# A change to a kernel

A Trainium2 kernel in raw Bass. Each change is traced through the code before it is run; then its result is given, and at the end why.

## The inputs

From the reference program:

~~~python
kernel_name = 'mk_seq_preln_d1_jaxref_r8_f6f91c'
~~~

The reference program's inputs, by name, type and shape:

~~~text
L0_attn_x: float32 [16, 256, 128]
L0_attn_Wd_q_w: float32 [128, 64]
L0_attn_Wd_q_b: float32 [64]
L0_attn_Wu_q_w: float32 [64, 128]
L0_attn_Wu_q_b: float32 [128]
L0_attn_Wq_r_w: float32 [64, 128]
L0_attn_Wq_r_b: float32 [128]
L0_attn_Wk_r_w: float32 [128, 128]
L0_attn_Wk_r_b: float32 [128]
L0_attn_Wd_kv_w: float32 [128, 64]
L0_attn_Wd_kv_b: float32 [64]
L0_attn_Wu_k_w: float32 [64, 128]
L0_attn_Wu_k_b: float32 [128]
L0_attn_Wu_v_w: float32 [64, 128]
L0_attn_Wu_v_b: float32 [128]
L0_attn_Wo_w: float32 [128, 128]
L0_attn_Wo_b: float32 [128]
L0_ffn_gate_w: float32 [128, 24]
L0_ffn_gate_b: float32 [24]
L0_ffn_w1: float32 [24, 128, 512]
L0_ffn_b1: float32 [24, 512]
L0_ffn_w2: float32 [24, 512, 128]
L0_ffn_b2: float32 [24, 128]
~~~

## The kernel

This version passes the check below. Parts that the changes do not touch are left out, as marked.

~~~python
from contextlib import ExitStack
import numpy as np
import concourse.bass as bass
from concourse import mybir
F32 = mybir.dt.float32
BF16 = mybir.dt.bfloat16
U32 = mybir.dt.uint32
I32 = mybir.dt.int32
ALU = mybir.AluOpType
ACT = mybir.ActivationFunctionType
AX = mybir.AxisListType
P = 128
NB, S, D = 16, 256, 128
H, HD = 16, 8
DQ = 64
NE, DF, TOPK = 24, 512, 2
FC = DF // P
QT = S // P
T = NB * S
NT = T // P
NG = 4
NQ = H // NG
NP = 3
QW = NG * HD
KR = NP * NP * HD
SCALE = float(H + 2 * DQ) ** -0.5
EPS = 1e-5
REG = T + P
ROWW = D + 4
TILES = (TOPK * T + NE * (P - 1)) // P
UNROLL, SLOTS = 8, 8
TILES = -(-TILES // UNROLL) * UNROLL
CHUNK = 4
PADR = 1 + QT
PLAN = 13
C_ID, C_TRI, C_ONE = 0, P, 2 * P
C_COS = 3 * P
C_SIN = C_COS + 2 * S
C_EXP = C_SIN + 2 * S
C_BASE = C_EXP + NE
C_PART = C_BASE + NE
C_PAD = C_PART + 1
NCONST = C_PAD + 1
W_D = 0
W_U = W_D + P
W_KR = W_U + 5 * P
W_O = W_KR + 2 * P
W_G = W_O + P
W_B1 = W_G + NE
W_B = W_B1 + NE * FC
NW = W_B + 7
R_V, R_O, R_G = 0, P, 2 * P
NR = R_G + NE
def by_dimension():
    return np.arange(D).reshape(H, HD).T.reshape(-1)
def by_half():
    return np.arange(D).reshape(H // 8, NG, 2, HD).transpose(0, 2, 1, 3).reshape(-1)
# ... lines 58 to 78 left out
def result_rows():
    p, t, k = np.ogrid[0:P, 0:NT, 0:TOPK]
    return (TOPK * (P * t + p) + k).astype(np.uint32).reshape(P, NT * TOPK)
def build(nc, x_in, w_in, r_in, b2_in, w1_in, w2_in, c_in, rows_in, out):
    with ExitStack() as ctx:
        def sb(name, shape, dt=F32):
            return ctx.enter_context(nc.sbuf_tensor(name, shape, dt))
        def ps(name, shape):
            return ctx.enter_context(nc.psum_tensor(name, shape, F32))
        def sem(name):
            return ctx.enter_context(nc.semaphore(name))
        dispatched = nc.dram_tensor("dispatched", ((NE + 1) * REG, ROWW), F32, kind="Internal").ap()
        parts_out = nc.dram_tensor("parts_out", (2, NP, D * S), BF16, kind="Internal").ap()
        results = nc.dram_tensor("results", (TOPK * T, D), F32, kind="Internal").ap()
# ... lines 93 to 140 left out
        argf = sb("argf", [P, QT, TOPK])
        oh = sb("oh", [P, QT * TOPK, NE])
        chosen = sb("chosen", [P, QT, NE], BF16)
        rk = [sb(f"rk{i}", [P, QT + 1, NE]) for i in range(2)]
        ohrk = sb("ohrk", [P, QT * TOPK, NE])
        posf = sb("posf", [P, QT * TOPK])
        pos = sb("pos", [P, QT * TOPK], U32)
        count = sb("count", [P, 3, NE])
        counti = sb("counti", [P, NE], I32)
        past = sb("past", [P, 2, NE])
        place_ = sb("place_", [P, 4])
        table = sb("table", [1, 2, P], I32)
        ends = sb("ends", [1, NE], I32)
        padt = qkp[:, :, :, :].rearrange("p z i s -> p (z i s)")[:, 0:2 * PADR * ROWW].bitcast(F32).rearrange("p (k w) -> p k w", k=PADR)
        warm = sb("warm", [P, 1])
        gates = sb("gates", [P, NT, TOPK])
        gtmp = sb("gtmp", [P, 2, NT])
        tin = [sb(f"tin{i}", [P, ROWW]) for i in range(SLOTS)]
        ridx = [sb(f"ridx{i}", [P, 1], U32) for i in range(SLOTS)]
        tT = [turn1[:, 0:P], turn2[:, 0:P]]
        w1s = [vm[i // 2][:, :, :, :].rearrange("p t j f -> p (t j f)")[:, i % 2 * (DF + D):(i % 2 + 1) * (DF + D)]
               for i in range(4)]
        hT = [pr[i][:, :, 0, 0:P] for i in range(2)]
        yo = [sb(f"yo{i}", [P, D]) for i in range(SLOTS)]
        s1 = [ps(f"s1_{i}", [P, QT, S]) for i in range(2)]
# ... lines 166 to 173 left out
        lead_banks = [pa, *(bank[:, :, :].rearrange("p t s -> p (t s)") for bank in s2)]
        def own_columns(i, first):
            v = vm[i][:, :, :, :]
            return bass.AP(tensor=v.tensor, offset=v.offset + first,
                           ap=[v.ap[0], [NG * 2 * QW, QT * NQ], [2 * QW + HD, NG], [1, HD]])
        ident = consts[:, C_ID:C_ID + P]
        mturn = pm[0:NP * NG, 0:S]
        IN_USE = 2 * H * S // DF
        SPREAD = 16 * (NP + 1)
# ... lines 183 to 192 left out
        stored_parts, spread_in, neg_st = sem("stored_parts"), sem("spread_in"), sem("neg_st")
        s2_full, exp_done, pv_full, norm_st = sem("s2_full"), sem("exp_done"), sem("pv_full"), sem("norm_st")
        ln1_st, rstd1_st, xn_done, xb_done = sem("ln1_st"), sem("rstd1_st"), sem("xn_done"), sem("xb_done")
        xT_full, xT_done, ct_full, ct_done = sem("xT_full"), sem("xT_done"), sem("ct_full"), sem("ct_done")
        r1_full, r1_done, r2_full, r2_done = sem("r1_full"), sem("r1_done"), sem("r2_full"), sem("r2_done")
        turn_st, qk_full, qk_done = sem("turn_st"), sem("qk_full"), sem("qk_done")
        v_full, vst_done, v_done = sem("v_full"), sem("vst_done"), sem("v_done")
        wo_full, x2_done, ln2_st, rstd2_st, xn2_done = sem("wo_full"), sem("x2_done"), sem("ln2_st"), sem("rstd2_st"), sem("xn2_done")
        centred, twin_done, xc_done = sem("centred"), sem("twin_done"), sem("xc_done")
        x2T_full, x2T_done, gate_full, sc_done = sem("x2T_full"), sem("x2T_done"), sem("gate_full"), sem("sc_done")
        top_st, chosen_done, rank_full, rank_done = sem("top_st"), sem("chosen_done"), sem("rank_full"), sem("rank_done")
        pos_st, idx_done, sent = sem("pos_st"), sem("idx_done"), sem("sent")
        plan_st, table_full, table_done, pads_out, ends_done = sem("plan_st"), sem("table_full"), sem("table_done"), sem("pads_out"), sem("ends_done")
        gate_st, gexp_done = sem("gate_st"), sem("gexp_done")
        tile_in = [sem(f"tile_in{i}") for i in range(SLOTS)]
        tile_out = [sem(f"tile_out{i}") for i in range(SLOTS)]
        tT_full, tT_done, ridx_done, w1_done = sem("tT_full"), sem("tT_done"), sem("ridx_done"), sem("w1_done")
        h_full, gelu_done, y_full, y_done = sem("h_full"), sem("gelu_done"), sem("y_full"), sem("y_done")
        back = [sem(f"back{i}") for i in range(NT // CHUNK)]
        weighed, summed, stored = sem("weighed"), sem("summed"), sem("stored")
        final = [sem(f"final{i}") for i in range(2)]
        def wait(eng, s, value):
            if isinstance(value, int) and value <= 0:
                return
            eng.wait_ge(s, value)
        def known_count(eng, value):
            return value if isinstance(value, int) else eng.compute_val(value)
        def wait_apart(eng, s, value):
            if isinstance(value, int):
                wait(eng, s, value)
                return
            value = known_count(eng, value)
            eng.wait_ge(ld_c, 16)
            eng.wait_ge(s, value)
        def pipeline(eng, step):
            step(0, 0)
            step(1, 1)
            with eng.Fori(0, (NB - 6) // 2) as i:
                for odd in range(2):
                    step(i * 2 + (2 + odd), odd)
            for b in range(NB - 4, NB + 2):
                step(b, b % 2)
        def tile_pipeline(eng, step):
            turns = TILES // UNROLL
            for k in range(UNROLL):
# ... lines 238 to 243 left out
        def chunk(c):
            n = CHUNK * TOPK * D
            return w1[:, :, :].rearrange("p e f -> p (e f)")[:, c * n:(c + 1) * n].rearrange("p (t k d) -> p t k d", t=CHUNK, k=TOPK)
        class Tile:
            def __init__(self, turn, k, ahead):
                self.n = turn * UNROLL + (k + ahead)
                self.round, self.slot = turn * (UNROLL // SLOTS) + (k + ahead) // SLOTS, (k + ahead) % SLOTS
                self.pair = self.slot % 2
                self.real = not isinstance(self.n, int) or 0 <= self.n < TILES
        def expert_of(eng, tile):
            return eng.value_load(table[0:1, 0, bass.ds(tile.n, 1)], min_val=0, max_val=NE - 1)
        class Held:
            def __init__(self, b):
                known = isinstance(b, int)
                self.attend, self.lead, self.project, self.normalise = (not known or b + i < NB for i in range(4))
                self.route, self.send = (not known or 0 <= b - i < NB for i in (1, 2))
        def leading(b, s, q):
            return (b, s, q + 2) if q < 2 else (b + 1, 1 - s, q - 2)
        def turning(b, s, q):
            return (b, s, q + 1) if q < NQ - 1 else (b + 1, 1 - s, 0)
        SP_PADS = NE // 2
        def pad(eng, first, last):
            eng.wait_ge(ends_done, 1)
            with eng.Fori(0, (last - first) // 4) as i:
                for k in range(4):
                    end = eng.value_load(ends[0:1, bass.ds(i * 4 + (first + k), 1)], min_val=0, max_val=NE * REG - PADR * P)
                    eng.dma_start(dispatched[bass.ds(end, PADR * P), :].rearrange("(p k) w -> p k w", p=P),
                                  padt).then_inc(pads_out, 16)
        block = ctx.enter_context(nc.Block())
        @block.sync
        def _(sp):
            xv = x_in.rearrange("p (t d) -> p t d", t=NT)
            sp.dma_start(x_all[:, 0:2 * QT, :], xv[:, 0:2 * QT, :]).then_inc(ld_x0, 16)
            sp.dma_start(consts[:, 0:C_COS], c_in[:, 0:C_COS]).then_inc(ld_id, 16)
            sp.dma_start(wts[:, 0:W_O], w_in[:, 0:W_O]).then_inc(ld_w, 16)
            sp.dma_start(wts[:, W_O:NW], w_in[:, W_O:NW]).then_inc(ld_w, 16)
            sp.dma_start(consts[:, C_COS:NCONST], c_in[:, C_COS:NCONST]).then_inc(ld_c, 16)
            sp.dma_start(brow[:, :], r_in.partition_broadcast(P)).then_inc(ld_r, 16)
            sp.dma_start(x_all[:, 2 * QT:NT, :], xv[:, 2 * QT:NT, :]).then_inc(ld_x, 16)
            sp.dma_start(rows[:, :, :], rows_in.rearrange("p (t k) -> p t k", t=NT)).then_inc(ld_x, 16)
            w1v = w1_in.rearrange("p (e f) -> p e f", e=NE)
            w2v = w2_in.rearrange("p (e c d) -> p e c d", e=NE, c=FC)
            def store_parts(m):
                done, read = known_count(sp, m + 1), known_count(sp, m * SPREAD)
                wait(sp, part3_done, done)
                wait(sp, spread_in, read)
                sp.dma_start(parts_out.rearrange("z i (p s) -> p (z i) s", s=S),
                             qkp[:, :, :, :].rearrange("p z i s -> p (z i) s")).then_inc(stored_parts, 16)
# ... lines 292 to 302 left out
            def add_maxima(m, s, j):
                turned = known_count(sp, m * NQ + (j + 1))
                wait(sp, mt_done, turned)
                sp.dma_start(qrows[s][KR:KR + NP, NG * j:NG * j + NG, :], mrow[j % 2][:, :]).then_inc(max_in[j], 16)
            def step(b, s):
                held = Held(b)
                for q in range(NQ):
                    if held.lead if q == NQ - 1 else held.attend:
                        add_maxima(*turning(b, s, q))
                    if q == 0 and held.lead and not (isinstance(b, int) and b == 0):
                        spread_rows(b + 1, 1 - s)
                    if q == 1 and held.project and not (isinstance(b, int) and b < 2):
                        e = (b - 2) * (NE // (NB - 4))
                        sp.dma_start(w1[:, bass.ds(e, NE // (NB - 4)), 0:DF], w1v[:, bass.ds(e, NE // (NB - 4)), :]).then_inc(ld_w1, 16)
                    if q == 1 and isinstance(b, int) and b < 2:
                        e = slice(b * NE // 2, (b + 1) * NE // 2)
                        sp.dma_start(w1[:, e, DF:DF + D], b2_in.partition_broadcast(P).rearrange("p (e d) -> p e d", e=NE)[:, e, :]
                                     ).then_inc(ld_b2, 16)
                    if q == 1 and isinstance(b, int) and NB - 4 <= b < NB:
                        n = (NE - IN_USE) // 4
                        e = IN_USE + n * (b - (NB - 4))
                        sp.dma_start(w2[:, e:e + n, :, :], w2v[:, e:e + n, :, :]).then_inc(ld_w2, 16)
                if held.project:
                    store_parts(b + 2)
            sp.wait_ge(neg_st, 2)
            store_parts(0)
            spread_rows(0, 0)
            store_parts(1)
            add_maxima(0, 0, 0)
            spread_rows(1, 1)
            pipeline(sp, step)
            def second_weights(first, last):
                for e in range(first, last, 4):
                    sp.dma_start(w2[:, e:e + 4, :, :], w2v[:, e:e + 4, :, :]).then_inc(ld_w2, 16)
            sp.wait_ge(s2_full, NB * H)
            second_weights(0, IN_USE // 2)
            pad(sp, 0, SP_PADS)
            sp.dma_start(dispatched[NE * REG:NE * REG + P, :], padt[:, 0, :]).then_inc(pads_out, 16)
            second_weights(IN_USE // 2, IN_USE)
            sp.wait_ge(table_done, 1)
            sp.wait_ge(sent, QT * TOPK * 16 * NB)
            def step(turn, k):
                t = Tile(turn, k, 0)
                if not t.real:
                    return
                first = sp.value_load(table[0:1, 1, bass.ds(t.n, 1)], min_val=0, max_val=NE * REG)
                wait(sp, ridx_done, t.n - (SLOTS - 1))
                sp.dma_start(tin[t.slot][:, :], dispatched[bass.ds(first, P), :]).then_inc(tile_in[t.slot], 16)
            tile_pipeline(sp, step)
            for u in range(SLOTS):
# ... lines 353 to 363 left out
        def _(pe):
            def pass1(m, s, h):
                if h == 0:
                    wait(pe, spread_in, (m + 1) * SPREAD)
                wait(pe, max_done, m * H + (h - 1))
                for t in range(QT):
                    mm = nc.tensor.matmul(s1[h % 2][:, t, :], qrows[s][0:KR, h, t * P:(t + 1) * P],
                                          krows[s][0:KR, h, :], start=True, stop=True)
                mm.then_inc(s1_full, 1)
            def turn_max(m, s, j):
                wait(pe, split_done, m * NQ + (j + 1))
                wait(pe, mt_done, m * NQ + j)
                for t in range(QT):
                    mm = nc.tensor.matmul(mturn[:, t * P:(t + 1) * P], mxp[j % 2][:, t, :, :].rearrange("p i g -> p (i g)"),
                                          ident16[:, :], start=True, stop=True)
                mm.then_inc(mt_full, 1)
            def pass2(b, s, h):
                if h % NG == 0:
                    wait(pe, max_in[h // NG], (b + 1) * 16)
                wait(pe, exp_done, b * H + (h - 1))
                for t in range(QT):
                    mm = nc.tensor.matmul(s2[h % 2][:, t, :], krows[s][0:KR + NP, h, t * P:(t + 1) * P],
                                          qrows[s][0:KR + NP, h, :], start=True, stop=True)
                mm.then_inc(s2_full, 1)
# ... lines 388 to 400 left out
            def x_turned(b):
                wait(pe, xn_done, b + 1)
                wait(pe, vst_done, b)
                for t in range(QT):
                    mm = nc.tensor.transpose(pb[:, t * P:(t + 1) * P], xn[:, t, :], ident)
                mm.then_inc(xT_full, 1)
            def compress(b):
                wait(pe, xT_done, b + 1)
                nc.tensor.matmul(pb[:, 0:S], wts[:, W_D:W_D + P], xnT[:, :], start=True, stop=True).then_inc(ct_full, 1)
            def rotary(b, turned, full, bank):
                wq = W_U + (1 + turned) * P
                wk = W_KR + turned * P
                nc.tensor.matmul(bank[:, 0:S], wts[:, wq:wq + P], ct[:, :], start=True, stop=True)
                nc.tensor.matmul(bank[:, S:2 * S], wts[:, wk:wk + P], xnT[:, :], start=True, stop=True).then_inc(full, 1)
            def plain(b, bank):
                nc.tensor.matmul(bank[:, 0:S], wts[:, W_U:W_U + P], ct[:, :], start=True, stop=True)
                nc.tensor.matmul(bank[:, S:2 * S], wts[:, W_U + 3 * P:W_U + 4 * P], ct[:, :], start=True, stop=True).then_inc(qk_full, 1)
            def values(b):
                for t in range(QT):
                    mm = nc.tensor.matmul(pb[:, t * P:(t + 1) * P], ct[:, t * P:(t + 1) * P],
                                          wts[:, W_U + 4 * P:W_U + 5 * P], start=True, stop=True)
                mm.then_inc(v_full, 1)
            def project_out(b):
                wait(pe, norm_st, b + 1)
                wait(pe, rank_done, b + 1)
                for t in range(QT):
                    mm = nc.tensor.matmul(pa[:, t * P:(t + 1) * P], outT[:, t * P:(t + 1) * P],
                                          wts[:, W_O:W_O + P], start=True, stop=True)
                mm.then_inc(wo_full, 1)
            def x2_turned(b, s):
                wait(pe, xn2_done, b + 1)
                for t in range(QT):
                    mm = nc.tensor.transpose(pa[:, t * P:(t + 1) * P], pay[:, t, 0, 0:D], ident)
                mm.then_inc(x2T_full, 1)
            def gate(b):
                wait(pe, x2T_done, b + 1)
                for t in range(QT):
                    mm = nc.tensor.matmul(pa[:, t * NE:(t + 1) * NE], xn2T[:, t * P:(t + 1) * P],
                                          wts[:, W_G:W_G + NE], start=True, stop=True)
                mm.then_inc(gate_full, 1)
# ... lines 441 to 449 left out
            def step(b, s):
                held = Held(b)
                for h in range(H):
                    q, g = divmod(h, NG)
                    if held.attend if q < 2 else held.lead:
                        m, ms, j = leading(b, s, q)
                        pass1(m, ms, NG * j + g)
                    if held.attend:
                        pass2(b, s, h)
                    if g == 1 and (held.lead if q == NQ - 1 else held.attend):
                        turn_max(*turning(b, s, q))
                    if held.send and (q, g) == (1, 1):
                        rank(b - 2)
                    if held.project and (q, g) == (0, 1):
                        x_turned(b + 2)
                    if g % 2 == 1:
                        if q == 0 and held.route:
                            weigh(b - 1, 1 - s, H - NG + g - 1)
                        elif q > 0 and held.attend:
                            weigh(b, s, h - NG - 1)
                    if held.project:
                        if (q, g) == (0, 2):
                            compress(b + 2)
                        elif (q, g) == (1, 1):
                            wait(pe, ct_done, b + 3)
                            rotary(b + 2, 0, r1_full, pb)
                        elif (q, g) == (2, 0):
                            wait(pe, r1_done, b + 3)
                            rotary(b + 2, 1, r2_full, pb)
                        elif (q, g) == (2, 3):
                            wait(pe, r2_done, b + 3)
                            plain(b + 2, pb)
                        elif (q, g) == (3, 1):
                            wait(pe, qk_done, b + 3)
                            values(b + 2)
                    if held.send:
                        if (q, g) == (0, 0):
                            gate(b - 2)
                    if held.route:
                        if (q, g) == (2, 2):
                            project_out(b - 1)
                        elif (q, g) == (3, 3):
                            x2_turned(b - 1, 1 - s)
# ... lines 493 to 513 left out
            pipeline(pe, step)
            pe.wait_ge(plan_st, PLAN)
            pe.wait_ge(rank_done, NB + 1)
            for i in range(2):
                mm = nc.tensor.transpose(pa[0:1, i * P:(i + 1) * P], place_[:, i:i + 1], ident)
            mm.then_inc(table_full, 1)
            pe.wait_ge(table_done, 1)
            pe.wait_ge(ld_w2, 16 * (4 + IN_USE // 4))
            def turn_tile(t):
                wait(pe, tile_in[t.slot], (t.round + 1) * 16)
                nc.tensor.transpose(tps[t.pair][:, 0:P], tin[t.slot][:, 0:D], ident).then_inc(tT_full, 1)
            def hidden(t):
                wait(pe, tT_done, t.n + 1)
                for c in range(FC):
                    mm = nc.tensor.matmul(hps[t.pair][:, :, :].rearrange("p a s -> p (a s)")[:, c * P:(c + 1) * P],
                                          w1s[t.slot % 4][:, c * P:(c + 1) * P], tT[t.pair], start=True, stop=True)
                mm.then_inc(h_full, 1)
            def result(t, e):
                wait(pe, gelu_done, t.n + 1)
                wait(pe, y_done, t.n - 1)
                for c in range(FC):
                    mm = nc.tensor.matmul(yps[t.pair][:, 0, 0:D], hT[t.pair][:, c, :],
                                          w2[:, bass.ds(e, 1), c, :].rearrange("p o d -> p (o d)"), start=(c == 0), stop=(c == FC - 1))
                mm.then_inc(y_full, 1)
# ... lines 538 to 550 left out
        def _(act):
            def exponents(b, h):
                if h % NG == 0:
                    wait(act, pv_full, b * H + (h - NG))
                wait(act, s2_full, b * H + (h + 1))
                nc.scalar.activation(pr[h // NG % 2][:, h % NG, :, :], s2[h % 2][:, :, :], ACT.Exp,
                                     scale=SCALE).then_inc(exp_done, 1)
            def take_maxima(m, j):
                wait(act, mt_full, m * NQ + (j + 1))
                if j < 2:
                    wait(act, max_in[j + 2], m * 16)
                else:
                    wait(act, max_in[j - 2], (m + 1) * 16)
                nc.scalar.copy(mrow[j % 2][:, :], mturn).then_inc(mt_done, 1)
            def first_part(b):
                wait(act, qk_done, b + 1)
                wait(act, stored_parts, b * 16)
                nc.scalar.copy(qkp[:, :, 0, :], qk[:, :].rearrange("p (z s) -> p z s", z=2)).then_inc(part1_done, 1)
            def second_part(b):
                wait(act, rest_done, b + 1)
                nc.scalar.copy(qkp[:, :, 1, :], rest[:, :].rearrange("p (z s) -> p z s", z=2)).then_inc(part2_done, 1)
            def take_xT(b):
                wait(act, xT_full, b + 1)
                nc.scalar.copy(xnT[:, :], pb[:, 0:S]).then_inc(xT_done, 1)
            def take_ct(b):
                wait(act, ct_full, b + 1)
                nc.scalar.activation(ct[:, :], pb[:, 0:S], ACT.Identity, bias=wts[:, W_B:W_B + 1]).then_inc(ct_done, 1)
            def take_weighted(b):
                wait(act, pv_full, (b + 1) * H)
                wait(act, part3_done, min(b + 3, NB) if isinstance(b, int) else b + 3)
                nc.scalar.copy(weighed_sb, pv[:, :, :]).then_inc(pv_done, 1)
            def spread_sums(b):
                wait(act, pv_done, b + 1)
                wait(act, norm_st, b)
                for j in range(NQ):
                    r = QW * (2 * (j % 2) + 1)
                    last = nc.scalar.copy(sums[QW * j:QW * (j + 1), :], weighed_sb[r:r + QW, j // 2, :])
                last.then_inc(sums_done, 1)
            def spread_weighted(b):
                wait(act, wo_full, b)
                for j in range(NQ):
                    r = 2 * QW * (j % 2)
                    last = nc.scalar.copy(outT[QW * j:QW * (j + 1), :], weighed_sb[r:r + QW, j // 2, :])
                last.then_inc(nums_done, 1)
            def take_x2T(b):
                wait(act, x2T_full, b + 1)
                nc.scalar.copy(xn2T[:, :], pa[:, 0:S]).then_inc(x2T_done, 1)
            def step(b, s):
                held = Held(b)
                for h in range(H):
                    q, g = divmod(h, NG)
                    if g == 1 and (held.lead if q == NQ - 1 else held.attend):
                        m, _, j = turning(b, s, q)
                        take_maxima(m, j)
                    if held.attend:
                        exponents(b, h)
                    if held.route and (q, g) == (3, 3) and not (isinstance(b, int) and b == NB):
                        take_x2T(b - 1)
                    if held.project:
                        if (q, g) == (0, 1):
                            wait(act, vst_done, b + 2)
                            take_xT(b + 2)
                        elif (q, g) == (0, 3):
                            take_ct(b + 2)
                        elif (q, g) == (3, 1):
                            first_part(b + 2)
                        elif (q, g) == (3, 2):
                            second_part(b + 2)
                    if held.route:
                        if (q, g) == (0, 3):
                            take_weighted(b - 1)
                            spread_sums(b - 1)
                        elif (q, g) == (1, 2):
                            spread_weighted(b - 1)
            act.wait_ge(ld_id, 16)
            nc.scalar.copy(ident16[:, :], ident).then_inc(id_done, 1)
            act.wait_ge(ld_w, 32)
            for m in range(2):
                wait(act, vst_done, m)
                take_xT(m)
                take_ct(m)
                first_part(m)
                second_part(m)
            take_maxima(0, 0)
            pipeline(act, step)
            pad(act, SP_PADS, NE)
            act.wait_ge(gate_st, 1)
            nc.scalar.activation(gtmp[:, 1, :], gtmp[:, 0, :], ACT.Exp).then_inc(gexp_done, 1)
            act.wait_ge(gexp_done, 1)
            nc.scalar.activation(warm[:, :], gtmp[:, 1, 0:1], ACT.Gelu)
            act.wait_ge(table_done, 1)
            def tile_step(turn, k):
                t = Tile(turn, k, 0)
                if not t.real:
                    return
                e = expert_of(act, t)
                wait(act, h_full, t.n + 1)
                for c in range(FC):
                    last = nc.scalar.activation(hT[t.pair][:, c, :], hps[t.pair][:, :, :].rearrange("p a s -> p (a s)")[:, c * P:(c + 1) * P],
                                                ACT.Gelu, bias=wts[:, bass.ds(e * FC + (W_B1 + c), 1)])
                last.then_inc(gelu_done, 1)
            tile_pipeline(act, tile_step)
            act.wait_ge(gate_st, 4)
            for c in range(NT // CHUNK):
                act.wait_ge(back[c], 16)
                for i in range(CHUNK):
                    t = c * CHUNK + i
                    y = chunk(c)[:, i, 1, :]
                    last = nc.scalar.activation(y, y, ACT.Copy, scale=gates[:, t, 1:2])
                last.then_inc(weighed, 1)
        @block.vector
        def _(dve):
            def maximum(m, s, j, g):
                h = NG * j + g
                wait(dve, s1_full, m * H + (h + 1))
                nc.vector.tensor_reduce(mx[j % 2][:, :, g], s1[h % 2][:, :, :], AX.X, ALU.max).then_inc(max_done, 1)
            def split_first(m, j):
                n = m * NQ + j
                wait(dve, max_done, m * H + NG * (j + 1))
                wait(dve, mt_full, n - 1)
                nc.vector.tensor_copy(mxp[j % 2][:, :, 0, :], mx[j % 2][:, :, :]).then_inc(split_st, 1)
            def split_second(m, j):
                x, xp = mx[j % 2][:, :, :], mxp[j % 2]
                wait(dve, split_st, (m * NQ + j) * 3 + 1)
                nc.vector.tensor_tensor(xp[:, :, 1, :], x, xp[:, :, 0, :], ALU.subtract).then_inc(split_st, 1)
                nc.vector.tensor_tensor(mrest[:, :, :], x, xp[:, :, 0, :], ALU.subtract).then_inc(split_st, 1)
            def split_third(m, j):
                xp = mxp[j % 2]
                wait(dve, split_st, (m * NQ + j) * 3 + 3)
                nc.vector.tensor_tensor(xp[:, :, 2, :], mrest[:, :, :], xp[:, :, 1, :], ALU.subtract).then_inc(split_done, 1)
            def split_maxima(m, j):
                split_first(m, j)
                split_second(m, j)
                split_third(m, j)
            def stats_x(first, last):
                for t in range(first, last):
                    nc.vector.bn_stats(st1[:, t, :], x_all[:, t, :]).then_inc(ln1_st, 1)
                dve.wait_ge(ln1_st, first + last)
                for t in range(first, last):
                    nc.vector.bn_aggr(mv1[:, t, :], st1[:, t, :]).then_inc(ln1_st, 1)
            def normalise_x(b):
                dve.wait_ge(rstd1_st, 2 if b < 2 else 4)
                wait(dve, xT_full, b)
                for t in range(QT):
                    last = nc.vector.tensor_scalar(xn[:, t, :], x_all[:, bass.ds(b * QT + t, 1), :].rearrange("p o d -> p (o d)"),
                                                   mv1[:, bass.ds(b * QT + t, 1), 0:1].rearrange("p o d -> p (o d)"),
                                                   rstd1[:, bass.ds(b * QT + t, 1)], ALU.subtract, ALU.mult)
                last.then_inc(xn_done, 1)
            def take_rotary(b, full, turn, col, done, free, bank):
                wait(dve, full, b + 1)
                wait(dve, turn_st, b * 2)
                if free:
                    wait(dve, qk_done, b)
                nc.vector.tensor_tensor(turn[:, :], bank[:, :], consts[:, col:col + 2 * S], ALU.mult).then_inc(done, 1)
            def take_qk(b, bank):
                wait(dve, qk_full, b + 1)
                wait(dve, turn_st, (b + 1) * 2)
                wait(dve, rest_done, b)
                nc.vector.tensor_tensor(qk[:, :], bank[:, :], turn1[:, :], ALU.add).then_inc(qk_done, 1)
            def leave(b):
                wait(dve, part1_done, b + 1)
                wait(dve, part3_done, b)
                nc.vector.tensor_tensor(rest[:, :].rearrange("p (z s) -> p z s", z=2), qk[:, :].rearrange("p (z s) -> p z s", z=2),
                                        qkp[:, :, 0, :], ALU.subtract).then_inc(rest_done, 1)
            def take_values(b):
                wait(dve, v_full, b + 1)
                wait(dve, v_done, b)
                nc.vector.tensor_tensor(vst[:, :, :], pb[:, 0:S].rearrange("p (t d) -> p t d", t=QT),
                                        brow[:, None, R_V:R_V + P].broadcast_to([P, QT, D]), ALU.add).then_inc(vst_done, 1)
            INV = 4
            def invert_sums(b, t):
                if t == 0:
                    wait(dve, sums_done, b + 1)
                some = sums[:, t * S // INV:(t + 1) * S // INV]
                nc.vector.reciprocal(some, some).then_inc(inv_st, 1)
            def normalise_out(b):
                wait(dve, nums_done, b + 1)
                wait(dve, inv_st, (b + 1) * INV)
                nc.vector.tensor_tensor(outT[:, :], outT[:, :], sums[:, :], ALU.mult).then_inc(norm_st, 1)
            def take_out(b):
                wait(dve, wo_full, b + 1)
                wait(dve, xb_done, b + 1)
                xs = x_all[:, bass.ds(b * QT, QT), :]
                nc.vector.tensor_tensor(xs, pa[:, 0:S].rearrange("p (t d) -> p t d", t=QT), xs, ALU.add).then_inc(x2_done, 1)
            def row_stats(b):
                wait_apart(dve, x2_done, b + 1)
                for t in range(QT):
                    nc.vector.bn_stats(st2[:, t, :], x_all[:, bass.ds(b * QT + t, 1), :].rearrange("p o d -> p (o d)")).then_inc(ln2_st, 1)
            def row_means(b):
                wait_apart(dve, ln2_st, b * 2 * QT + QT)
                for t in range(QT):
                    nc.vector.bn_aggr(mv2[:, t, :], st2[:, t, :]).then_inc(ln2_st, 1)
            TOP = 7
            def gate_scores(b):
                wait(dve, gate_full, b + 1)
                nc.vector.tensor_tensor(sc[:, :, :], pa[:, 0:QT * NE].rearrange("p (t e) -> p t e", t=QT),
                                        brow[:, None, R_G:R_G + NE].broadcast_to([P, QT, NE]), ALU.add).then_inc(sc_done, 1)
            def best_scores(b):
                wait_apart(dve, sc_done, b + 1)
                for t in range(QT):
                    nc.vector.max(top8[:, t, :], sc[:, t, :]).then_inc(top_st, 1)
            def best_experts(b):
                wait_apart(dve, top_st, b * TOP + 2)
                for t in range(QT):
                    nc.vector.max_index(arg8[:, t, :], top8[:, t, :], sc[:, t, :]).then_inc(top_st, 1)
                nc.vector.tensor_copy(top_all[:, bass.ds(b * QT, QT), :], top8[:, :, 0:TOPK]).then_inc(top_st, 1)
            def expert_numbers(b):
                wait(dve, top_st, b * TOP + 5)
                nc.vector.tensor_copy(argf[:, :, :], arg8[:, :, 0:TOPK]).then_inc(top_st, 1)
            def mark(b):
                wait(dve, top_st, b * TOP + 6)
                nc.vector.tensor_tensor(oh[:, :, :], argf[:, :, :].rearrange("p t k -> p (t k)")[:, :, None].broadcast_to([P, QT * TOPK, NE]),
                                        consts[:, None, C_EXP:C_EXP + NE].broadcast_to([P, QT * TOPK, NE]), ALU.is_equal).then_inc(top_st, 1)
            def mark_tokens(b):
                wait(dve, top_st, (b + 1) * TOP)
                wait(dve, rank_full, b)
                ov = oh[:, :, :].rearrange("p (t k) e -> p t k e", k=TOPK)
                nc.vector.tensor_tensor(chosen[:, :, :], ov[:, :, 0, :], ov[:, :, 1, :], ALU.add).then_inc(chosen_done, 1)
            POS = 3
            def next_rows(b, s):
                wait(dve, rank_full, b + 1)
                wait(dve, rank_done, b + 1)
                nc.vector.tensor_tensor(rk[s][:, :, :], pa[:, 0:(QT + 1) * NE].rearrange("p (t e) -> p t e", e=NE),
                                        rk[1 - s][:, QT:QT + 1, :].broadcast_to([P, QT + 1, NE]), ALU.add).then_inc(rank_done, 1)
            def choose_rows(b, s):
                wait(dve, rank_done, b + 2)
                nc.vector.tensor_tensor(ohrk[:, :, :].rearrange("p (t k) e -> p t k e", k=TOPK),
                                        oh[:, :, :].rearrange("p (t k) e -> p t k e", k=TOPK),
                                        rk[s][:, 0:QT, None, :].broadcast_to([P, QT, TOPK, NE]), ALU.mult).then_inc(pos_st, 1)
            def sum_rows(b):
                wait(dve, pos_st, b * POS + 1)
                nc.vector.tensor_reduce(posf[:, :], ohrk[:, :, :], AX.X, ALU.add).then_inc(pos_st, 1)
            def place(b):
                wait(dve, pos_st, b * POS + 2)
                nc.vector.tensor_copy(pos[:, :], posf[:, :]).then_inc(pos_st, 1)
            def make_padding():
                dve.wait_ge(stored_parts, NB * 16)
                nc.vector.memset(padt, 0.0).then_inc(pad_st, 1)
                dve.wait_ge(pad_st, 1)
                nc.vector.tensor_copy(padt[:, :, D].bitcast(U32),
                                      consts[:, C_PAD:C_PAD + 1].broadcast_to([P, PADR])).then_inc(pad_st, 1)
            def mark_ends(s):
                dve.wait_ge(pad_st, 2)
                dve.wait_ge(rank_done, NB)
                nc.vector.tensor_copy(ends[:, :], rk[s][0:1, QT, :]).then_inc(ends_done, 1)
            def step(b, s):
                held = Held(b)
                for h in range(H):
                    q, g = divmod(h, NG)
                    straight = isinstance(b, int) and b >= NB
                    if isinstance(b, int) and b == 0 and q < 2 and g == 0:
                        stats_x((10 + 3 * q) * QT, (13 + 3 * q) * QT)
                    if held.project and (q, g) == (3, 2):
                        leave(b + 2)
                    if (q, g) == (3, 0):
                        if held.project:
                            take_qk(b + 2, pb)
                        if held.route:
                            row_means(b - 1)
                    leads = held.attend if q < 2 else held.lead
                    m, ms, j = leading(b, s, q)
                    if leads:
# ... lines 813 to 815 left out
                    if held.send:
                        if (q, g) == (0, 0):
                            gate_scores(b - 2)
                        elif (q, g) == (0, 1):
                            best_scores(b - 2)
                        elif (q, g) == (0, 2):
                            best_experts(b - 2)
                        elif (q, g) == (0, 3):
                            expert_numbers(b - 2)
                        elif (q, g) == (1, 1):
                            next_rows(b - 2, s)
                            if straight:
                                if b == NB:
                                    mark_ends(s)
                                choose_rows(b - 2, s)
                                sum_rows(b - 2)
                                place(b - 2)
                        elif (q, g) == (1, 2) and not straight:
                            sum_rows(b - 2)
                    if held.project:
                        if (q, g) == (1, 2):
                            take_rotary(b + 2, r1_full, turn1, C_COS, r1_done, True, pb)
                        elif (q, g) == (2, 1):
                            take_rotary(b + 2, r2_full, turn2, C_SIN, r2_done, False, pb)
                        elif (q, g) == (3, 3):
                            take_values(b + 2)
                    if held.route:
# ... lines 843 to 849 left out
                        elif (q, g) == (2, 3):
                            take_out(b - 1)
                    if leads and g == NG - 1:
                        split_second(m, j)
                    if held.send:
                        if (q, g) == (0, 3):
                            mark(b - 2)
                        elif (q, g) == (1, 1) and not straight:
                            choose_rows(b - 2, s)
                        elif (q, g) == (1, 2) and not straight:
                            place(b - 2)
                    if isinstance(b, int) and b == NB - 1 and (q, g) == (2, 0):
                        make_padding()
                    if leads and g == NG - 1:
                        split_third(m, j)
                    if held.send and (q, g) == (0, 3):
                        mark_tokens(b - 2)
                    if held.route:
                        if (q, g) == (2, 0):
                            normalise_out(b - 1)
                        elif (q, g) == (2, 3):
                            row_stats(b - 1)
                        elif (q, g) == (3, 3) and isinstance(b, int) and b == NB:
                            dve.wait_ge(x2T_full, NB)
                            nc.vector.tensor_copy(xn2T[:, :], pa[:, 0:S]).then_inc(x2T_done, 1)
            links = [0]
            def link(ins):
                links[0] += 1
                ins.then_inc(plan_st, 1)
                dve.wait_ge(plan_st, links[0])
            nc.vector.memset(vm[0][:, :, :, :], 0.0).then_inc(set_v, 1)
            nc.vector.memset(pay[:, :, :, D:ROWW], 0.0).then_inc(set_v, 1)
# ... lines 882 to 889 left out
            nc.vector.tensor_copy(one16[:, :], consts[:, C_ONE:C_ONE + P]).then_inc(set_v, 1)
            nc.vector.tensor_copy(rk[1][:, QT, :], consts[:, C_BASE:C_BASE + NE]).then_inc(rank_done, 1)
            dve.wait_ge(set_v, 4)
            nc.vector.memset(own_columns(1, QW), 1.0).then_inc(set_v, 1)
# ... lines 894 to 926 left out
            after = rk[(NB - 1) % 2][:, QT, :]
            dve.wait_ge(rank_done, NB + 1)
            link(nc.vector.tensor_tensor(count[:, 0, :], after, consts[:, C_BASE:C_BASE + NE], ALU.subtract))
            link(nc.vector.tensor_scalar(counti[:, :], count[:, 0, :], float(P - 1), None, ALU.add))
# ... lines 931 to 942 left out
            assert links[0] == PLAN
            dve.wait_ge(table_full, 1)
            nc.vector.tensor_copy(table[:, :, :].rearrange("p a s -> p (a s)"), pa[0:1, 0:2 * P]).then_inc(table_done, 1)
            nc.vector.tensor_tensor(gtmp[:, 0, :], top_all[:, :, 1], top_all[:, :, 0], ALU.subtract).then_inc(gate_st, 1)
            dve.wait_ge(table_done, 1)
            def take_tile(t):
                wait(dve, tT_full, t.n + 1)
                nc.vector.tensor_copy(tT[t.pair], tps[t.pair][:, 0:P]).then_inc(tT_done, 1)
                wait(dve, tile_out[t.slot], t.round * 16)
                nc.vector.tensor_copy(ridx[t.slot][:, :], tin[t.slot][:, D:D + 1].bitcast(U32)).then_inc(ridx_done, 1)
            def take_weights(t, e):
                wait(dve, y_done, t.n - 3)
                nc.vector.tensor_copy(w1s[t.slot % 4], w1[:, bass.ds(e, 1), :].rearrange("p o f -> p (o f)")).then_inc(w1_done, 1)
            def take_result(t):
                wait(dve, y_full, t.n + 1)
                nc.vector.tensor_tensor(yo[t.slot][:, :], yps[t.pair][:, 0, 0:D], w1s[t.slot % 4][:, DF:DF + D], ALU.add).then_inc(y_done, 1)
# ... lines 959 to 966 left out
            dve.wait_ge(ld_b2, 32)
            dve.wait_ge(ld_w1, 16 * (NB - 4))
            for t in (Tile(0, 0, 0), Tile(0, 0, 1)):
                take_weights(t, expert_of(dve, t))
# ... lines 971 to 979 left out
            for c in range(NT // CHUNK):
# ... lines 981 to 983 left out
                for i in range(CHUNK):
                    t = c * CHUNK + i
                    last = nc.vector.scalar_tensor_tensor(y[:, i, 0, :], y[:, i, 0, :], gates[:, t, 0:1], y[:, i, 1, :],
                                                          ALU.mult, ALU.add)
                last.then_inc(summed, 1)
                if c % 2 == 1:
                    dve.wait_ge(summed, c + 1)
# ... lines 991 to 993 left out
        def _(pool):
            def deviation(mv, ve, rstd, done, before):
                n = ve.shape[1]
                nc.gpsimd.tensor_tensor(ve, mv, powers[:, 1, 0:n], ALU.add).then_inc(done, 1)
                wait(pool, done, before + 1)
                nc.gpsimd.tensor_tensor(rstd, ve, powers[:, 0, 0:n], ALU.pow).then_inc(done, 1)
            def deviation_rows(b):
                wait(pool, ln2_st, (b + 1) * 2 * QT)
                deviation(mv2[:, :, 1], ve2[:, :], rstd2[:, :], rstd2_st, b * 2)
            def deviation_x(first, last, before):
                pool.wait_ge(ln1_st, 2 * last)
                deviation(mv1[:, first:last, 1], ve1[:, first:last], rstd1[:, first:last], rstd1_st, before)
            def add_out_bias(b):
                wait_apart(pool, xn_done, b + 1)
                xs = x_all[:, bass.ds(b * QT, QT), :]
                nc.gpsimd.tensor_tensor(xs, xs, brow[:, None, R_O:R_O + D].broadcast_to([P, QT, D]), ALU.add).then_inc(xb_done, 1)
            def add_biases(b):
                wait(pool, r1_done, b + 1)
                nc.gpsimd.tensor_tensor(turn1[:, :], turn1[:, :], biasqk[:, :, :].rearrange("p i s -> p (i s)"),
                                        ALU.add).then_inc(turn_st, 1)
            def sum_turns(b):
                wait(pool, r2_done, b + 1)
                wait(pool, turn_st, b * 2 + 1)
                nc.gpsimd.tensor_tensor(turn1[:, :], turn1[:, :], turn2[:, :], ALU.add).then_inc(turn_st, 1)
            def third_part(b):
                wait(pool, part2_done, b + 1)
                nc.gpsimd.tensor_tensor(qkp[:, :, 2, :], rest[:, :].rearrange("p (z s) -> p z s", z=2),
                                        qkp[:, :, 1, :], ALU.subtract).then_inc(part3_done, 1)
# ... lines 1022 to 1030 left out
            def twin_rows(b):
                wait(pool, rstd2_st, (b + 1) * 2)
                second = pay[:, :, 1, 0:D]
                nc.gpsimd.tensor_tensor(second, second, rstd2[:, :, None].broadcast_to([P, QT, D]), ALU.mult).then_inc(twin_done, 1)
            def normalise_x(b):
                if isinstance(b, int) and b < 5:
                    pool.wait_ge(rstd1_st, 8 if b == 4 else 6)
                wait_apart(pool, xT_full, b)
                nc.gpsimd.tensor_tensor(xn[:, :, :], x_all[:, bass.ds(b * QT, QT), :],
                                        mv1[:, bass.ds(b * QT, QT), 0:1].broadcast_to([P, QT, D]), ALU.subtract).then_inc(xc_done, 1)
                wait_apart(pool, xc_done, b - 2)
                nc.gpsimd.tensor_tensor(xn[:, :, :], xn[:, :, :], rstd1[:, bass.ds(b * QT, QT), None].broadcast_to([P, QT, D]),
                                        ALU.mult).then_inc(xn_done, 1)
            def give_values(b, s):
                wait(pool, vst_done, b + 1)
                wait_apart(pool, pv_full, (b - 1) * H)
                nc.gpsimd.tensor_copy(own_columns(s, 0),
                                      vst[:, :, :].rearrange("p t (j g d) -> p (t j) g d", j=NQ, g=NG)).then_inc(v_done, 1)
            def send(b, s):
                wait(pool, twin_done, b + 1)
                nc.gpsimd.tensor_copy(pay[:, :, :, D].bitcast(U32),
                                      rows[:, bass.ds(b * QT, QT), :]).then_inc(idx_done, 1)
                wait(pool, idx_done, b + 1)
                if isinstance(b, int) and b == NB - 1:
                    pool.wait_ge(pads_out, 16 * (NE + 1))
                wait_apart(pool, pos_st, (b + 1) * 3)
                for t in range(QT):
                    for k in range(TOPK):
                        n = t * TOPK + k
                        nc.gpsimd.indirect_dma_start(
                            dispatched, bass.IndirectOffsetOnAxis(ap=pos[:, n:n + 1], axis=0),
                            pay[:, t, k, :], None).then_inc(sent, 16)
            def step(b, s):
                held = Held(b)
                if isinstance(b, int) and b == 1:
                    deviation_x(10 * QT, NT, 6)
                if held.project:
                    add_out_bias(b + 2)
                if held.normalise:
                    normalise_x(b + 3)
                if held.lead:
                    give_values(b + 1, 1 - s)
                if held.project:
                    add_biases(b + 2)
                if held.send:
                    send(b - 2, s)
                if held.project:
                    sum_turns(b + 2)
                if held.route:
                    deviation_rows(b - 1)
                    normalise_rows(b - 1)
                if held.project:
                    third_part(b + 2)
                if held.route:
                    twin_rows(b - 1)
            def minus_one(i):
                nc.gpsimd.memset(spread[64:96, i, 1, :, :].rearrange("p h s -> p (h s)"), -1.0).then_inc(neg_st, 1)
# ... lines 1088 to 1124 left out
def kernel(**inputs):
# ... lines 1126 to 1129 left out
    def turned(w):
        return w.reshape(*w.shape[:-1], D // 2, 2)[..., ::-1].reshape(w.shape)
    def col(v):
        return v.reshape(-1, 1)
    def heads(w):
        return w[..., by_dimension()]
# ... lines 1136 to 1151 left out
    aps = [nc.dram_tensor("in_" + k, v.shape, mybir.dt.from_np(v.dtype), kind="ExternalInput").ap() for k, v in arrays.items()]
    out = nc.dram_tensor("out", (P, NT * D), F32, kind="ExternalOutput").ap()
# ... lines 1154 to 1158 left out
~~~

## The check

Each version is built for the chip and then run in the instruction-level simulator with its race detector on. The run must end, and the outputs must be finite and agree with the reference within bounds. A version can fail by a data race, a semaphore race, a deadlock, NaN or inf, wrong values, a read of memory that it has not written, or a refusal by the build. The simulator fills memory that was never written with NaN and refuses most reads of bytes that still belong to an earlier tile. The race detector takes semaphore waits and drains, with what follows from them, as order. Queue order serves between TensorE's matmuls and transposes, except in the row-tile case below; on another engine it does not order a compute instruction's write after an earlier compute instruction's read, whatever the distance. It also counts as data races, when nothing orders them, two engines on one PSUM bank and 32-partition quadrant, reads included; two matmuls from different row tiles of one tiling mode into one bank and quadrant; and two Pool instructions in which different Q7 cores both read or both write the same 16 partitions, the cores being counted from each operand's start partition. A wait on an engine's compute instruction covers its earlier compute instructions. Most reads of SBUF or PSUM bytes last written under another tensor's name are refused, padding included.

## Change 1, to the kernel above

~~~diff
--- before.py
+++ after.py
@@ -31,7 +31,7 @@
 UNROLL, SLOTS = 8, 8
 TILES = -(-TILES // UNROLL) * UNROLL
 CHUNK = 4
-PADR = 1 + QT
+PADR = 1 + 2 * QT
 PLAN = 13
 C_ID, C_TRI, C_ONE = 0, P, 2 * P
 C_COS = 3 * P
@@ -150,7 +150,7 @@
         past = sb("past", [P, 2, NE])
         place_ = sb("place_", [P, 4])
         table = sb("table", [1, 2, P], I32)
-        ends = sb("ends", [1, NE], I32)
+        ends = sb("ends", [1, 2, NE], I32)
         padt = qkp[:, :, :, :].rearrange("p z i s -> p (z i s)")[:, 0:2 * PADR * ROWW].bitcast(F32).rearrange("p (k w) -> p k w", k=PADR)
         warm = sb("warm", [P, 1])
         gates = sb("gates", [P, NT, TOPK])
@@ -261,14 +261,15 @@
             return (b, s, q + 2) if q < 2 else (b + 1, 1 - s, q - 2)
         def turning(b, s, q):
             return (b, s, q + 1) if q < NQ - 1 else (b + 1, 1 - s, 0)
-        SP_PADS = NE // 2
-        def pad(eng, first, last):
-            eng.wait_ge(ends_done, 1)
+        EARLY, SP_PADS = 8, 16
+        def pad(eng, late, first, last):
+            tiles = PADR - QT * late
+            eng.wait_ge(ends_done, 1 + late)
             with eng.Fori(0, (last - first) // 4) as i:
                 for k in range(4):
-                    end = eng.value_load(ends[0:1, bass.ds(i * 4 + (first + k), 1)], min_val=0, max_val=NE * REG - PADR * P)
-                    eng.dma_start(dispatched[bass.ds(end, PADR * P), :].rearrange("(p k) w -> p k w", p=P),
-                                  padt).then_inc(pads_out, 16)
+                    end = eng.value_load(ends[0:1, late, bass.ds(i * 4 + (first + k), 1)], min_val=0, max_val=NE * REG - tiles * P)
+                    eng.dma_start(dispatched[bass.ds(end, tiles * P), :].rearrange("(p k) w -> p k w", p=P),
+                                  padt[:, 0:tiles, :]).then_inc(pads_out, 16)
         block = ctx.enter_context(nc.Block())
         @block.sync
         def _(sp):
@@ -334,10 +335,11 @@
             def second_weights(first, last):
                 for e in range(first, last, 4):
                     sp.dma_start(w2[:, e:e + 4, :, :], w2v[:, e:e + 4, :, :]).then_inc(ld_w2, 16)
+            pad(sp, 0, 0, EARLY)
+            sp.dma_start(dispatched[NE * REG:NE * REG + P, :], padt[:, 0, :]).then_inc(pads_out, 16)
             sp.wait_ge(s2_full, NB * H)
             second_weights(0, IN_USE // 2)
-            pad(sp, 0, SP_PADS)
-            sp.dma_start(dispatched[NE * REG:NE * REG + P, :], padt[:, 0, :]).then_inc(pads_out, 16)
+            pad(sp, 1, EARLY, SP_PADS)
             second_weights(IN_USE // 2, IN_USE)
             sp.wait_ge(table_done, 1)
             sp.wait_ge(sent, QT * TOPK * 16 * NB)
@@ -633,7 +635,7 @@
                 second_part(m)
             take_maxima(0, 0)
             pipeline(act, step)
-            pad(act, SP_PADS, NE)
+            pad(act, 1, SP_PADS, NE)
             act.wait_ge(gate_st, 1)
             nc.scalar.activation(gtmp[:, 1, :], gtmp[:, 0, :], ACT.Exp).then_inc(gexp_done, 1)
             act.wait_ge(gexp_done, 1)
@@ -789,10 +791,10 @@
                 dve.wait_ge(pad_st, 1)
                 nc.vector.tensor_copy(padt[:, :, D].bitcast(U32),
                                       consts[:, C_PAD:C_PAD + 1].broadcast_to([P, PADR])).then_inc(pad_st, 1)
-            def mark_ends(s):
+            def mark_ends(b, s):
                 dve.wait_ge(pad_st, 2)
-                dve.wait_ge(rank_done, NB)
-                nc.vector.tensor_copy(ends[:, :], rk[s][0:1, QT, :]).then_inc(ends_done, 1)
+                dve.wait_ge(rank_done, b)
+                nc.vector.tensor_copy(ends[:, b - (NB - 1), :], rk[s][0:1, QT, :]).then_inc(ends_done, 1)
             def step(b, s):
                 held = Held(b)
                 for h in range(H):
@@ -826,7 +828,7 @@
                             next_rows(b - 2, s)
                             if straight:
                                 if b == NB:
-                                    mark_ends(s)
+                                    mark_ends(b, s)
                                 choose_rows(b - 2, s)
                                 sum_rows(b - 2)
                                 place(b - 2)
@@ -860,6 +862,7 @@
                             place(b - 2)
                     if isinstance(b, int) and b == NB - 1 and (q, g) == (2, 0):
                         make_padding()
+                        mark_ends(b, s)
                     if leads and g == NG - 1:
                         split_third(m, j)
                     if held.send and (q, g) == (0, 3):
@@ -1051,8 +1054,8 @@
                 nc.gpsimd.tensor_copy(pay[:, :, :, D].bitcast(U32),
                                       rows[:, bass.ds(b * QT, QT), :]).then_inc(idx_done, 1)
                 wait(pool, idx_done, b + 1)
-                if isinstance(b, int) and b == NB - 1:
-                    pool.wait_ge(pads_out, 16 * (NE + 1))
+                if isinstance(b, int) and b >= NB - 2:
+                    pool.wait_ge(pads_out, 16 * (1 + (EARLY if b == NB - 2 else NE)))
                 wait_apart(pool, pos_st, (b + 1) * 3)
                 for t in range(QT):
                     for k in range(TOPK):
~~~

### Trace

1. The hunks, in order.
- `PADR` goes from 3 to 5, which resizes `padt`, a view of `qkp`.
- `ends` becomes `[1, 2, NE]`.
- `pad` takes `late`. It waits `ends_done >= 1 + late`, reads `ends[0:1, late, ...]` and writes 5 tiles (late=0) or 3 tiles (late=1).
- SP issues early pads for experts 0..7 and the spare tile before the `s2_full` wait, and late pads for 8..15 after `second_weights`.
- ACT issues late pads for 16..23.
- `mark_ends(b, s)` writes slot `b - 15` and runs at step 15 and step 16.
- Pool's `send` waits `pads_out` at batch 14 (16*9 = 144) and at batch 15 (16*25 = 400).

2. Does `padt` still fit? `qkp` holds z=2, i=3, s=256, so 1536 bf16 per partition. The slice `2 * PADR * ROWW` is 2*5*132 = 1320. It fits, and the bitcast gives 660 = 5*132 floats. `make_padding` writes all five tiles after `stored_parts >= 256`. The index column gets `[P, PADR]` from a broadcast of matching width. Late pads read `padt[:, 0:3, :]`, all of it written.

3. Which positions does `mark_ends` see? `rank_done` starts at 1 from the base copy, and each `next_rows` adds 1. Step 15 (s=1) runs `next_rows(13, 1)` at (1,1), making `rank_done` 15. `mark_ends(15, 1)` at (2,0) waits for 15 and reads `rk[1]`, the ends after batch 13. Step 16 writes `rk[0]` for batch 14, with `rank_done` 16, and `mark_ends(16, 0)` waits for 16. `rk[1]` is next overwritten at step 17, later on the same engine; the explicit `rank_done` waits carry its order with the completed copy. Both slots hold the right values.

4. Are five tiles enough? After batch 13, batches 14 and 15 can each add at most 256 rows to an expert, so 512 plus 127 padding rows. 640 covers that. The largest count then is 14*256 = 3584, and 3584 + 640 = 4224 = `REG`, so a pad stays inside its expert's region. Late: 3840 + 384 = 4224 as well. The `max_val` bounds agree.

5. Do the DMA counts agree? Early 8 (two trips of four), late SP 8, late ACT 8, spare 1: 25, which is `NE + 1`. The wait of 400 is the full total.

6. Is there a cycle? SP's early pad needs `ends_done` 1, from DVE at step 15. Pool's batch-14 send at step 16 needs only the nine early DMAs. DVE reaches the second `mark_ends` through `gate_scores(14)` and `rank_full >= 15`, neither of which needs that send. SP's late pads need `s2_full >= 256` and `ends_done >= 2`. No cycle appears in the printed lines.

7. Do late pads touch rows of batch 14? Late pads start at the end after batch 14; batch-14 sends for experts 8..23 land before that. The rows are disjoint. For experts 0..7 the early pad covers the very rows that batch 14 then overwrites, so the wait for 144 is the only order there.

8. Does reaching 144 mean that the nine early DMAs have landed? `pads_out` is one semaphore, incremented by all 25 DMAs from two queues. Late DMAs wait only `ends_done >= 2`. That increment comes from `mark_ends(b, s)` in DVE step 16 at (1,1), before `place(14)`. Nothing in its chain passes through Pool's wait: `send(14)` is the first thing Pool does in step 16 (`project`, `normalise` and `lead` are false), and DVE has not yet asked for `deviation_rows(15)`.

9. Can ACT be at its pad by then? ACT's step 16 runs `take_weighted(15)`, `spread_sums(15)` and `spread_weighted(15)`, waiting for `pv_full >= 256`, `part3_done >= 16`, `pv_done >= 16`, `norm_st >= 15` and `wo_full >= 15`. These come from PE, DVE, Pool's step 13 and ACT itself, for batches up to 14 in the last two. None needs the Pool wait of `send(14)`. Then `pad(act, 1, SP_PADS, NE)` issues eight DMAs, 128 counts, with no wait on `pads_out`.

10. SP's own late pads follow `s2_full >= 256` and `ends_done >= 2`; SP never waits for its early pads to finish. Does the queue order them? The Trainium skill's DMA page says completion is not FIFO per issuing engine, and that two DMAs in flight sharing a semaphore can fill each other's count before the earlier data has fully landed. So the queue gives no order.

11. Numbers for one bad schedule: one early pad of an expert in 0..7 is still short. Eight early DMAs give 128, and one ACT late pad gives 16: 144. Pool passes while the pad for, say, expert 7 still writes. With `pos_st >= 45` met, the scatter of batch 14 writes the same rows of `dispatched`, and the pad may then overwrite tokens with zeros and the pad index.

12. Does `pos_st >= 45` close it? `place(14)` follows `mark_ends(16, 0)` on DVE, but that orders the send behind DVE only, not behind the early DMAs. In fact it means that late pads are already allowed when the send goes. The old kernel had only the wait for 400, the full total, which no partial mix can meet. Nothing else orders it.

13. Remaining places. `ends` slots 0 and 1 are different bytes, so SP's loads of slot 0 do not meet the write of slot 1. `second_weights(0, IN_USE // 2)` keeps its `s2_full` wait. Early pads read `qkp`, whose last writers and stores finished at `stored_parts` 256. The added operands are the same kinds as before: DVE SBUF copies and plain DMAs. The growth of `ends` is 96 bytes.

14. Weighing: sizes, slots, bounds and totals hold. The one fault is the partial wait on `pads_out` at 144, which early and late increments can both meet. Whether a given run shows overlapping rows depends on timing, but the ambiguity holds whatever the order of landing. It is met at Pool's wait, before the scatter that would be the resulting data race. The forecast is a semaphore race.

Verdict before the run: it fails with a semaphore race (chance of passing: 17 in 100).

### Result

The version failed with a semaphore race.

~~~text
SemaphoreRace: Pool (I-8141) waits for semaphore $179 pads_out >= 144, which can be met by SP (I-308) (incremented it to 16), SP (I-328) (incremented it to 32), SP (I-348) (incremented it to 48), SP (I-368) (incremented it to 64), SP (I-308) (incremented it to 80), SP (I-328) (incremented it to 96), SP (I-348) (incremented it to 112), SP (I-368) (incremented it to 128), SP (I-371) (incremented it to 144) and also by SP (I-348) (incremented it to 48), SP (I-368) (incremented it to 64), SP (I-308) (incremented it to 80), SP (I-328) (incremented it to 96), SP (I-348) (incremented it to 112), SP (I-368) (incremented it to 128), SP (I-371) (incremented it to 144), Activation (I-4506) (incremented it to 160), SP (I-402) (incremented it to 176): on hardware the wait may pass after either.
~~~

## Trying a fix

Step 8, with steps 9 to 11, already found this fault. `pads_out >= 144` counts eight early pads and the spare tile, SP (I-308) to (I-371). The message's second list admits Activation (I-4506) and SP (I-402), late pads issued without waiting for those nine. Both late queues need that wait.

~~~diff
--- before.py
+++ after.py
@@ -266,4 +266,6 @@
             tiles = PADR - QT * late
             eng.wait_ge(ends_done, 1 + late)
+            if late:
+                eng.wait_ge(pads_out, 16 * (1 + EARLY))
             with eng.Fori(0, (last - first) // 4) as i:
                 for k in range(4):
~~~

Every late increment now follows the nine that 144 counts, on SP and on ACT, so it cannot stand in for one of them; the total stays 400. SP issues all nine before its own wait, and they need only `ends_done` 1 from DVE step 15, so no cycle appears. No semaphore or memory is added. What remains is the detector's view of two queues waiting on the same count, or a race in `dispatched` that the first fault hid. Chance of passing: 87 in 100.

The patched version passed the check.

The pass bears out that late increments could stand in for early ones; the patched version was not run on a chip. The patch cures the fault: both late queues now wait for the counted nine. It gives up overlap between early and late pads, and SP's `second_weights(IN_USE // 2, IN_USE)` queues behind that wait. "they need only `ends_done` 1" is too narrow: SP first finishes `pipeline(sp, step)`, with its waits on `mt_done`.

## Why change 1 failed

A wait for at least a count is safe when each increment it does not count comes after the wait, or after the increments that it does count; the late pads came after neither. A count does not say which DMAs raised it. Before the change the one wait, 16 × 25 = 400, was the full total.

A chip can be harmed. The Trainium skill's DMA page says that completion is not FIFO per issuing engine, so a late-landing pad could erase tokens of batch 14. That damage itself is not run.

The trace in hindsight. The forecast was right, by the real cause. Steps 8 to 11 decided it, and the mix in step 11 is sound.

False details: step 6, "needs only the nine early DMAs": the send also waits for `pos_st` 45. Step 8, "Late DMAs wait only `ends_done >= 2`": SP's late pads also follow `s2_full` 256, as step 10 says. Step 13, "whose last writers and stores finished at `stored_parts` 256": the last writers are `make_padding`'s memset and copy, after that wait, closed by `pad_st` 2.

Step 6's "no cycle" leaned on left-out lines of `rank`; the patched version, with the same pad order and one more wait on each late queue, ran to its end and settles that doubt.

To carry over. When a wait for the full total of a semaphore is split into an earlier partial wait, check whether any increment it does not count, from the same queue or another, can come before both that wait and the end of the intended ones; if so, order it after the wait, or make its issuer wait for that partial count first, or give each group its own semaphore.
